# A change to a kernel

A Trainium2 kernel in raw Bass. Each change is traced through the code before it is run; then its result is given, and at the end why.

## The inputs

From the reference program:

~~~python
kernel_name = 'mk_rec_standalone_d1_rec_r8_1fd4c3'
~~~

The reference program's inputs, by name, type and shape:

~~~text
r_candidate_features: float32 [512, 128]
r_history_features: float32 [512, 200, 128]
r_history_length: int32 [512]
L0_rec_Wi: float32 [128, 64]
L0_rec_bi: float32 [64]
L0_rec_Wq: float32 [64, 64]
L0_rec_Wk: float32 [64, 64]
L0_rec_Wv: float32 [64]
L0_rec_W1: float32 [192, 128]
L0_rec_b1: float32 [128]
L0_rec_g1: float32 [128]
L0_rec_be1: float32 [128]
L0_rec_m1: float32 [128]
L0_rec_v1: float32 [128]
L0_rec_W2: float32 [128, 64]
L0_rec_b2: float32 [64]
L0_rec_g2: float32 [64]
L0_rec_be2: float32 [64]
L0_rec_m2: float32 [64]
L0_rec_v2: float32 [64]
L0_rec_W3: float32 [64, 32]
L0_rec_b3: float32 [32]
L0_rec_g3: float32 [32]
L0_rec_be3: float32 [32]
L0_rec_m3: float32 [32]
L0_rec_v3: float32 [32]
L0_rec_Wo: float32 [32, 1]
L0_rec_bo: float32 [1]
~~~

## The kernel

This version passes the check below.

~~~python
from contextlib import ExitStack
import concourse.bass as bass
from concourse import mybir
F32 = mybir.dt.float32
BF16 = mybir.dt.bfloat16
I32 = mybir.dt.int32
ALU = mybir.AluOpType
ACT = mybir.ActivationFunctionType
USERS, SEQ, FEAT, EMB = 512, 200, 128, 64
HID1, HID2, HID3 = 128, 64, 32
BN_EPS = 1e-05
MASKED = -1e30
HALF = USERS // 2
QUADS = HALF // 2
QCOLS = 2 * SEQ
UNITS = QUADS // 2
SB_QUADS = 8
SB_UNITS = SB_QUADS // 2
UNIT_PAIRS = 4
SB_START = (*range(0, UNITS - SB_UNITS, SB_UNITS), UNITS - 4, UNITS - 2, UNITS)
SUPERBLOCKS = len(SB_START) - 1
LAST = SUPERBLOCKS - 1
LOAD_SLOTS = 6
KEPT_SLOTS = 20
HID_SLOTS = 2 * SB_QUADS
DELAY = 7
SCORE_AT = SB_UNITS + 1
SCORED_IN = {SB_START[j] + SCORE_AT: j for j in range(LAST - 1)}
WARMUPS = 8
MORE_WARMUPS = 4
GAP_WARMUPS = 2
COPIES = 3
TILE_ROWS = 8
FREE_AT = UNITS - DELAY
PART_UNITS = FREE_AT
MLP_PARTS = (slice(0, UNIT_PAIRS * PART_UNITS), slice(UNIT_PAIRS * PART_UNITS, HALF))
PARAM_COLS = {}
_at = 0
for _name, _width in (("wi", EMB), ("wiT", FEAT), ("wk2", 2 * EMB), ("wq2", 2 * EMB), ("bi", 1), ("wv", 1),
                      ("keep1", 1), ("keep2", 1), ("row", 1), ("w1", 3 * HID1), ("w2", HID2), ("w3", HID3), ("wo", 1),
                      ("bo", 1), ("b", 3), ("g", 3), ("be", 3), ("m", 3), ("v", 3)):
    PARAM_COLS[_name] = (_at, _width)
    _at += _width
PARAMS = _at
EARLY = PARAM_COLS["w1"][0]
def build(nc, hist_dram, cand_dram, params_dram, lens_dram, out_dram):
    with ExitStack() as ctx:
        def sb(name, shape, dt=F32):
            return ctx.enter_context(nc.sbuf_tensor(name, shape, dt))
        def psum(name, shape):
            return ctx.enter_context(nc.psum_tensor(name, shape, F32))
        def sem(name):
            return ctx.enter_context(nc.semaphore(name))
        params = sb("params", [128, PARAMS])
        def param(name, rows=slice(0, 128)):
            at, width = PARAM_COLS[name]
            return params[rows, at:at + width]
        def key_weights(h):
            at = PARAM_COLS["wk2"][0]
            return params[64 * h:64 * h + 64, at:at + EMB]
        history = sb("history", [128, LOAD_SLOTS, 2, 4, SEQ])
        candT = sb("candT", [128, 2, QUADS, 2])
        row_item = sb("row_item", [128, 2 * TILE_ROWS, EMB])
        warmup = sb("warmup", [128, QCOLS], BF16)
        lens_raw = sb("lens_raw", [128, HALF + SUPERBLOCKS], I32)
        lens = sb("lens", [128, HALF + SUPERBLOCKS])
        pair_len = lens[:, 0:HALF]
        row_len = lens[:, HALF:HALF + SUPERBLOCKS]
        folded = sb("folded", [128, EMB])
        wv_rows = sb("wv_rows", [128, 2, 4, 32])
        cand = sb("cand", [128, HALF])
        query_bias = sb("query_bias", [128, 1])
        query = sb("query", [128, HALF])
        item = sb("item", [128, SEQ])
        spread = sb("spread", [128, 2 * TILE_ROWS, EMB], BF16)
        hidden = sb("hidden", [128, HID_SLOTS, 2, SEQ])
        kept = sb("kept", [128, KEPT_SLOTS, 2, SEQ])
        scratch = sb("scratch", [128, 2, 2, SEQ])
        mask_bias = sb("mask_bias", [128, 2, SEQ])
        scores = sb("scores", [128, 2, SEQ])
        neg_max = sb("neg_max", [128, 2])
        weights = sb("weights", [128, 2, SEQ])
        weight_sum = sb("weight_sum", [128, 2])
        inv_sum = sb("inv_sum", [128, 2])
        part_a = sb("part_a", [128, SEQ], BF16)
        part_b = sb("part_b", [128, SEQ], BF16)
        attn = sb("attn", [128, SEQ])
        rest = sb("rest", [128, SEQ])
        parts = sb("parts", [128, 2, SEQ], BF16)
        hist_sum = sb("hist_sum", [128, HALF])
        attended = sb("attended", [128, HALF])
        bias_columns = sb("bias_columns", [128, HALF])
        average = sb("average", [128, HALF])
        inv_len = sb("inv_len", [128, HALF])
        count = sb("count", [128, HALF])
        bn_scale = sb("bn_scale", [128, 3])
        bn_shift = sb("bn_shift", [128, 3])
        bn_power = sb("bn_power", [128, 3])
        x1 = sb("x1", [HID1, 2, HALF])
        x2 = sb("x2", [HID2, 2, HALF])
        x3 = sb("x3", [HID3, 2, HALF])
        table_loader = sb("table_loader", [1, 1])
        result = sb("result", [1, 2, HALF])
        hist_ps = psum("hist_ps", [128, 2, 512])
        key_ps = psum("key_ps", [128, 2, 512])
        score_ps = psum("score_ps", [128, 2, 512])
        attn_ps = psum("attn_ps", [128, 2, 512])
        w1 = param("w1").rearrange("p (c n) -> p c n", c=3)
        z1 = hist_ps[:, :, 0:HALF]
        z2, z3, z4 = (score_ps[0:n, j % 2, :].rearrange("p (h n) -> p h n", h=2)
                      for n, j in ((HID2, LAST - 1), (HID3, LAST - 1), (1, LAST)))
        def superblock(unit):
            j = sum(start <= unit for start in SB_START) - 1
            return j, unit - SB_START[j]
        def attn_banks(unit):
            return key_ps if unit > FREE_AT and (unit - FREE_AT) % 2 == 1 else attn_ps
        def key_banks(unit):
            return hist_ps if unit == UNITS - 1 else key_ps
        warmup_cleared = sem("warmup_cleared")
        early_landed = sem("early_landed")
        late_landed = sem("late_landed")
        cand_landed = sem("cand_landed")
        lens_landed = sem("lens_landed")
        batch_landed = [sem(f"batch_landed{i}") for i in range(LOAD_SLOTS)]
        first_quad_landed = sem("first_quad_landed")
        item_made = sem("item_made")
        row_item_made = sem("row_item_made")
        spread_made = sem("spread_made")
        wv_steps = sem("wv_steps")
        wv_ready = sem("wv_ready")
        lens_ready = sem("lens_ready")
        folded_product = sem("folded_product")
        folded_ready = sem("folded_ready")
        bias_product = sem("bias_product")
        bias_ready = sem("bias_ready")
        query_product = sem("query_product")
        query_ready = sem("query_ready")
        cand_product = sem("cand_product")
        cand_ready = sem("cand_ready")
        hist_ready = sem("hist_ready")
        masked_summed = sem("masked_summed")
        key_ready = sem("key_ready")
        relu_done = sem("relu_done")
        scored = sem("scored")
        mask_ready = sem("mask_ready")
        max_ready = sem("max_ready")
        exp_done = sem("exp_done")
        inv_ready = sem("inv_ready")
        split_steps = sem("split_steps")
        parts_ready = sem("parts_ready")
        attn_spread = sem("attn_spread")
        attn_summed = sem("attn_summed")
        bn_steps = sem("bn_steps")
        bn_ready = sem("bn_ready")
        count_ready = sem("count_ready")
        inv_len_ready = sem("inv_len_ready")
        mean_steps = sem("mean_steps")
        average_ready = sem("average_ready")
        bias_columns_ready = sem("bias_columns_ready")
        z1_ready = sem("z1_ready")
        x1_ready = sem("x1_ready")
        z2_ready = sem("z2_ready")
        x2_ready = sem("x2_ready")
        z3_ready = sem("z3_ready")
        x3_ready = sem("x3_ready")
        z4_ready = sem("z4_ready")
        result_ready = sem("result_ready")
        result_stored = sem("result_stored")
        block = ctx.enter_context(nc.Block())
        def wait(eng, semaphore, value):
            if value > 0:
                eng.wait_ge(semaphore, value)
        @block.sync
        def _(sp):
            def load(unit):
                wait(sp, hist_ready, 2 * (unit - LOAD_SLOTS + 1))
                slot = unit % LOAD_SLOTS
                sp.dma_start(history[:, slot, :, :, :].rearrange("f h p s -> f (h p s)"),
                             hist_dram[unit, :, :]).then_inc(batch_landed[slot], 16)
            hist_quads = hist_dram[0, :, :].rearrange("f (h p s) -> f h p s", h=2, p=4)
            sp.dma_start(history[:, 0, :, 0:2, :], hist_quads[:, :, 0:2, :]).then_inc(first_quad_landed, 16)
            sp.dma_start(history[:, 0, :, 2:4, :], hist_quads[:, :, 2:4, :]).then_inc(batch_landed[0], 16)
            sp.dma_start(candT[:, :, :, :].rearrange("f h g v -> f (h g v)"), cand_dram).then_inc(cand_landed, 16)
            for unit in range(1, UNITS):
                load(unit)
                if unit == LOAD_SLOTS - 1:
                    sp.dma_start(params[:, EARLY:PARAMS], params_dram[:, EARLY:PARAMS]).then_inc(late_landed, 16)
            sp.wait_ge(result_ready, 2)
            sp.dma_start(out_dram.rearrange("(a n) -> a n", a=1), result[:, :, :].rearrange("a h n -> a (h n)")).then_inc(result_stored, 16)
            sp.wait_ge(result_stored, 16)
        @block.gpsimd
        def _(pool):
            pool.iota(item[:, :], pattern=[[1, SEQ]], base=0, channel_multiplier=0,
                      allow_small_or_imprecise_dtypes=True).then_inc(item_made, 1)
            pool.iota(row_item[:, :, :], pattern=[[1, 2 * TILE_ROWS], [0, EMB]], base=0, channel_multiplier=0,
                      allow_small_or_imprecise_dtypes=True).then_inc(row_item_made, 1)
            pool.memset(wv_rows[:, :, :, :], 0.0).then_inc(wv_steps, 1)
            pool.wait_ge(wv_steps, 1)
            for v in range(2):
                wv_view = wv_rows[:, v, :, :].rearrange("p k (c n) -> p k c n", n=TILE_ROWS)
                for j in range(2):
                    rows = wv_view[64 * j:64 * j + 64, :, 0:COPIES, :]
                    pool.affine_select(out=rows, in_=rows, compare_op=ALU.not_equal, fill=1.0, base=j ^ v,
                                       pattern=[[2, 4], [0, COPIES], [-1, TILE_ROWS]],
                                       channel_multiplier=0).then_inc(wv_steps, 1)
            pool.wait_ge(wv_steps, 5)
            pool.wait_ge(early_landed, 16)
            pool.tensor_scalar(wv_rows[:, :, :, :], wv_rows[:, :, :, :], param("wv"), 1.0, ALU.mult, ALU.mult).then_inc(wv_ready, 1)
            pool.wait_ge(row_item_made, 1)
            pool.tensor_scalar(spread[:, :, :], row_item[:, :, :], param("row"), 1.0,
                               ALU.is_equal, ALU.mult).then_inc(spread_made, 1)
            def mask(j):
                wait(pool, max_ready, j - 1)
                pool.tensor_scalar(mask_bias[:, j % 2, :], item[:, :], row_len[:, j:j + 1], MASKED,
                                   ALU.is_ge, ALU.mult).then_inc(mask_ready, 1)
            def split(j):
                bank = j % 2
                done = 4 * j
                pool.wait_ge(inv_ready, j + 1)
                wait(pool, parts_ready, j)
                pool.tensor_scalar(attn[:, :], weights[:, bank, :], inv_sum[:, bank:bank + 1], 1.0,
                                   ALU.mult, ALU.mult).then_inc(split_steps, 1)
                pool.tensor_scalar(part_a[:, :], weights[:, bank, :], inv_sum[:, bank:bank + 1], param("keep1"),
                                   ALU.mult, ALU.mult).then_inc(split_steps, 1)
                pool.wait_ge(split_steps, done + 2)
                pool.tensor_tensor(rest[:, :], attn[:, :], part_a[:, :], ALU.subtract).then_inc(split_steps, 1)
                pool.wait_ge(split_steps, done + 3)
                pool.tensor_scalar(part_b[:, :], rest[:, :], param("keep2"), 1.0,
                                   ALU.mult, ALU.mult).then_inc(split_steps, 1)
                pool.wait_ge(split_steps, done + 4)
                if j >= 2:
                    pool.wait_ge(attn_spread, SB_START[j - 1])
                pool.tensor_tensor(parts[:, bank, :], rest[:, :], part_b[:, :], ALU.subtract).then_inc(parts_ready, 1)
            def constants():
                pool.wait_ge(late_landed, 16)
                pool.memset(bn_power[:, :], -0.5).then_inc(bn_steps, 1)
                pool.tensor_scalar(bn_scale[:, :], param("v"), BN_EPS, None, ALU.add).then_inc(bn_steps, 1)
                pool.tensor_tensor(bn_shift[:, :], param("b"), param("m"), ALU.subtract).then_inc(bn_steps, 1)
                pool.wait_ge(bn_steps, 3)
                pool.tensor_tensor(bn_scale[:, :], bn_scale[:, :], bn_power[:, :], ALU.pow).then_inc(bn_steps, 1)
                pool.wait_ge(bn_steps, 4)
                pool.tensor_tensor(bn_scale[:, :], bn_scale[:, :], param("g"), ALU.mult).then_inc(bn_steps, 1)
                pool.wait_ge(bn_steps, 5)
                pool.tensor_tensor(bn_shift[:, :], bn_shift[:, :], bn_scale[:, :], ALU.mult).then_inc(bn_steps, 1)
                pool.wait_ge(bn_steps, 6)
                pool.tensor_tensor(bn_shift[:, :], bn_shift[:, :], param("be"), ALU.add).then_inc(bn_ready, 1)
                pool.wait_ge(count_ready, 1)
                pool.tensor_scalar(bias_columns[:, :], count[:, :], 0.0, param("bi"),
                                   ALU.mult, ALU.add).then_inc(bias_columns_ready, 1)
            pool.wait_ge(lens_ready, 1)
            mask(0)
            mask(1)
            pool.tensor_scalar(count[:, :], pair_len, float(SEQ), 0.0, ALU.min, ALU.max).then_inc(count_ready, 1)
            for j in range(SUPERBLOCKS):
                split(j)
                if j + 2 <= LAST:
                    mask(j + 2)
                if j == 1:
                    constants()
        @block.scalar
        def _(act):
            def relu(unit):
                act.wait_ge(key_ready, unit + 1)
                wait(act, scored, unit // SB_UNITS - 1)
                banks = key_banks(unit)
                for at in range(2):
                    g = 2 * unit + at
                    for v in range(2):
                        act.activation(hidden[:, g % HID_SLOTS, v, :], banks[:, v, at * SEQ:(at + 1) * SEQ], ACT.Relu,
                                       bias=query[:, 2 * g + v:2 * g + v + 1]).then_inc(relu_done, 1)
            def exponent(j):
                bank = j % 2
                act.wait_ge(max_ready, j + 1)
                wait(act, parts_ready, j - 1)
                act.activation(weights[:, bank, :], scores[:, bank, :], ACT.Exp, bias=neg_max[:, bank:bank + 1], scale=-1.0,
                               accum_out=weight_sum[:, bank:bank + 1]).then_inc(exp_done, 1)
            def mlp_stage(n, stage):
                pairs = MLP_PARTS[n]
                if stage == 1:
                    act.wait_ge(bn_ready, 1)
                    act.wait_ge(z1_ready, n + 1)
                    act.activation(x1[:, :, pairs], z1[:, :, pairs], ACT.Relu, bias=bn_shift[:, 0:1],
                                   scale=bn_scale[:, 0:1]).then_inc(x1_ready, 1)
                if stage == 2:
                    act.wait_ge(z2_ready, n + 1)
                    act.activation(x2[:, :, pairs], z2[:, :, pairs], ACT.Relu, bias=bn_shift[0:HID2, 1:2],
                                   scale=bn_scale[0:HID2, 1:2]).then_inc(x2_ready, 1)
                if stage == 3:
                    act.wait_ge(z3_ready, n + 1)
                    act.activation(x3[:, :, pairs], z3[:, :, pairs], ACT.Relu, bias=bn_shift[0:HID3, 2:3],
                                   scale=bn_scale[0:HID3, 2:3]).then_inc(x3_ready, 1)
                if stage == 4:
                    act.wait_ge(z4_ready, n + 1)
                    act.activation(result[:, :, pairs], z4[:, :, pairs], ACT.Sigmoid,
                                   bias=param("bo", slice(0, 1))).then_inc(result_ready, 1)
            act.dma_start(params[:, 0:EARLY], params_dram[:, 0:EARLY]).then_inc(early_landed, 16)
            act.dma_start(lens_raw[:, :], lens_dram).then_inc(lens_landed, 16)
            act.wait_ge(bias_product, 1)
            act.activation(query_bias[:, :], attn_ps[:, 1, 0:1], ACT.Copy).then_inc(bias_ready, 1)
            act.wait_ge(query_product, 1)
            act.wait_ge(bias_ready, 1)
            act.activation(query[:, :], attn_ps[:, 0, 0:HALF], ACT.Identity, bias=query_bias[:, 0:1]).then_inc(query_ready, 1)
            act.wait_ge(cand_product, 1)
            act.activation(cand[:, :], score_ps[:, 0, 0:HALF], ACT.Identity, bias=param("bi")).then_inc(cand_ready, 1)
            act.wait_ge(query_ready, 1)
            for unit in range(UNITS):
                if unit + 1 in SCORED_IN:
                    exponent(SCORED_IN[unit + 1])
                relu(unit)
                if unit == UNITS - 2:
                    exponent(LAST - 1)
            exponent(LAST)
            act.activation(table_loader[:, :], param("bo", slice(0, 1)), ACT.Sigmoid)
            mlp_stage(0, 1)
            mlp_stage(0, 2)
            mlp_stage(0, 3)
            mlp_stage(1, 1)
            mlp_stage(1, 2)
            mlp_stage(0, 4)
            mlp_stage(1, 3)
            mlp_stage(1, 4)
        @block.tensor
        def _(pe):
            def keep_busy(bank=1):
                pe.matmul(score_ps[:, bank, 0:QCOLS], warmup[:, 0:128], warmup[:, :], start=True, stop=True)
            def queries():
                for name in ("wk2", "wq2"):
                    product = pe.matmul(attn_ps[:, 1, 0:1], param(name, slice(0, EMB)), param("bi", slice(0, EMB)),
                                        start=(name == "wk2"), stop=(name == "wq2"))
                product.then_inc(bias_product, 1)
                pe.wait_ge(cand_landed, 16)
                pe.wait_ge(folded_ready, 1)
                by_column = attn_ps[:, 0, 0:HALF].rearrange("p (g v) -> p g v", v=2)
                for v in range(2):
                    for j in range(2):
                        product = pe.matmul(by_column[64 * j:64 * j + 64, :, v], folded[:, :], candT[:, j ^ v, :, v],
                                            start=True, stop=True)
                product.then_inc(query_product, 1)
                for h in range(2):
                    product = pe.matmul(score_ps[64 * h:64 * h + 64, 0, 0:HALF], param("wi"),
                                        candT[:, h, :, :].rearrange("f g v -> f (g v)"), start=True, stop=True)
                product.then_inc(cand_product, 1)
            def project(g):
                unit, at = divmod(g, 2)
                slot = unit % LOAD_SLOTS
                if g == 0:
                    pe.wait_ge(first_quad_landed, 16)
                elif at == 0 or g == 1:
                    pe.wait_ge(batch_landed[slot], 16 * (unit // LOAD_SLOTS + 1))
                wait(pe, masked_summed, 2 * (g - 1))
                for h in range(2):
                    product = pe.matmul(hist_ps[64 * h:64 * h + 64, g % 2, 0:QCOLS], param("wi"),
                                        history[:, slot, h, 2 * at:2 * at + 2, :].rearrange("f p s -> f (p s)"),
                                        start=True, stop=True)
                product.then_inc(hist_ready, 1)
            def keys(unit):
                first = 2 * unit % KEPT_SLOTS
                pe.wait_ge(masked_summed, 4 * (unit + 1))
                if unit < UNITS - 1:
                    wait(pe, relu_done, 4 * unit)
                banks = key_banks(unit)
                for j in range(2):
                    for h in range(2):
                        product = pe.matmul(banks[64 * j:64 * j + 64, h ^ j, 0:QCOLS], key_weights(h),
                                            kept[64 * h:64 * h + 64, first:first + 2, h ^ j, :], start=True, stop=True)
                product.then_inc(key_ready, 1)
            def score(j):
                start, end = SB_START[j], SB_START[j + 1]
                pe.wait_ge(relu_done, UNIT_PAIRS * end)
                wait(pe, max_ready, j - 1)
                for k in range(end - start):
                    for c in range(4):
                        quad = (2 * (start + k) + c // 2) % HID_SLOTS
                        product = pe.matmul(score_ps[32 * c:32 * c + 32, j % 2, 0:SEQ], wv_rows[:, c % 2, k, :],
                                            hidden[:, quad, c % 2, :], start=(k == 0), stop=(start + k == end - 1))
                product.then_inc(scored, 1)
            def spread_attn(unit):
                j, k = superblock(unit)
                if k == 0:
                    pe.wait_ge(parts_ready, j + 1)
                if unit == FREE_AT + 1:
                    pe.wait_ge(relu_done, 4 * (UNITS - 1))
                else:
                    wait(pe, attn_summed, UNIT_PAIRS * (unit - 1 if unit > FREE_AT else unit))
                banks = attn_banks(unit)
                for v in range(2):
                    for at in range(2):
                        rows = slice(64 * at, 64 * at + 64)
                        for h in range(2):
                            product = pe.matmul(banks[64 * h:64 * h + 64, at, v * SEQ:(v + 1) * SEQ],
                                                spread[rows, TILE_ROWS * v + 2 * k + h, :], parts[rows, j % 2, :],
                                                start=True, stop=True)
                product.then_inc(attn_spread, 1)
            def mlp_stage(n, stage):
                pairs = MLP_PARTS[n]
                if stage == 0:
                    pe.wait_ge(late_landed, 16)
                    pe.wait_ge(bias_columns_ready, 1)
                    for h in range(2):
                        rows = slice(64 * h, 64 * h + 64)
                        for c, x in ((1, cand), (0, bias_columns)):
                            pe.matmul(z1[:, h, pairs], w1[rows, c, :], x[rows, pairs],
                                      start=(c == 1), stop=False, skip_group_check=True)
                    pe.wait_ge(average_ready, n + 1)
                    for h in range(2):
                        rows = slice(64 * h, 64 * h + 64)
                        pe.matmul(z1[:, h, pairs], w1[rows, 2, :], average[rows, pairs],
                                  start=False, stop=False, skip_group_check=True)
                if stage == 1:
                    pe.wait_ge(attn_summed, pairs.stop)
                    for h in range(2):
                        rows = slice(64 * h, 64 * h + 64)
                        product = pe.matmul(z1[:, h, pairs], w1[rows, 0, :], attended[rows, pairs],
                                            start=False, stop=True, skip_group_check=True)
                    product.then_inc(z1_ready, 1)
                if stage == 2:
                    pe.wait_ge(x1_ready, n + 1)
                    pe.wait_ge(max_ready, LAST)
                    pe.matmul(z2[:, :, pairs], param("w2"), x1[:, :, pairs], start=True, stop=True).then_inc(z2_ready, 1)
                if stage == 3:
                    pe.wait_ge(x2_ready, n + 1)
                    pe.matmul(z3[:, :, pairs], param("w3", slice(0, HID2)), x2[:, :, pairs],
                              start=True, stop=True).then_inc(z3_ready, 1)
                if stage == 4:
                    pe.wait_ge(max_ready, SUPERBLOCKS)
                    pe.wait_ge(x3_ready, n + 1)
                    pe.matmul(z4[:, :, pairs], param("wo", slice(0, HID3)), x3[:, :, pairs],
                              start=True, stop=True).then_inc(z4_ready, 1)
            pe.wait_ge(warmup_cleared, 1)
            for _ in range(WARMUPS):
                keep_busy()
            pe.wait_ge(early_landed, 16)
            pe.matmul(attn_ps[:, 0, 0:EMB], param("wiT", slice(0, EMB)), param("wq2", slice(0, EMB))[:, 0:EMB],
                      start=True, stop=True).then_inc(folded_product, 1)
            for _ in range(MORE_WARMUPS):
                keep_busy()
            for unit in range(UNITS):
                project(2 * unit)
                if unit == 0:
                    for _ in range(GAP_WARMUPS):
                        keep_busy()
                project(2 * unit + 1)
                if unit == 0:
                    queries()
                if unit in SCORED_IN:
                    if unit == SCORE_AT:
                        pe.wait_ge(wv_ready, 1)
                        pe.wait_ge(cand_ready, 1)
                    score(SCORED_IN[unit])
                if unit >= DELAY:
                    if unit == DELAY:
                        pe.wait_ge(spread_made, 1)
                        pe.wait_ge(query_ready, 1)
                    spread_attn(unit - DELAY)
                if unit >= 1:
                    keys(unit - 1)
            first = UNITS - DELAY
            score(LAST - 1)
            keys(UNITS - 1)
            spread_attn(first)
            spread_attn(first + 1)
            score(LAST)
            spread_attn(first + 2)
            mlp_stage(0, 0)
            spread_attn(first + 3)
            mlp_stage(0, 1)
            spread_attn(first + 4)
            mlp_stage(0, 2)
            mlp_stage(1, 0)
            spread_attn(first + 5)
            spread_attn(first + 6)
            mlp_stage(0, 3)
            mlp_stage(1, 1)
            mlp_stage(1, 2)
            mlp_stage(0, 4)
            mlp_stage(1, 3)
            mlp_stage(1, 4)
        @block.vector
        def _(dve):
            def masked_sum(g):
                dve.wait_ge(hist_ready, g + 1)
                wait(dve, attn_summed, 2 * (g - KEPT_SLOTS + 1))
                for u in range(2):
                    col = 2 * g + u
                    dve.scalar_tensor_tensor(out=kept[:, g % KEPT_SLOTS, u, :], in0=item[:, :], scalar=pair_len[:, col:col + 1],
                                             in1=hist_ps[:, g % 2, u * SEQ:(u + 1) * SEQ], op0=ALU.is_lt, op1=ALU.mult,
                                             accum_out=hist_sum[:, col:col + 1]).then_inc(masked_summed, 1)
            def attended_sum(unit, pairs=range(UNIT_PAIRS)):
                dve.wait_ge(attn_spread, unit + 1)
                banks = attn_banks(unit)
                for c in pairs:
                    at, v = divmod(c, 2)
                    q = 2 * unit + at
                    col = UNIT_PAIRS * unit + c
                    wait(dve, attn_summed, col - 3)
                    dve.tensor_tensor_reduce(scratch[:, at, v, :], banks[:, at, v * SEQ:(v + 1) * SEQ], kept[:, q % KEPT_SLOTS, v, :],
                                             1.0, 0.0, ALU.mult, ALU.add, attended[:, col:col + 1]).then_inc(attn_summed, 1)
            def maximum(j):
                bank = j % 2
                dve.wait_ge(scored, j + 1)
                dve.wait_ge(mask_ready, j + 1)
                wait(dve, exp_done, j - 1)
                dve.tensor_tensor_reduce(scores[:, bank, :], score_ps[:, bank, 0:SEQ], mask_bias[:, bank, :], -1.0, 3e38,
                                         ALU.add, ALU.min, neg_max[:, bank:bank + 1]).then_inc(max_ready, 1)
            def invert(j):
                bank = j % 2
                dve.wait_ge(exp_done, j + 1)
                dve.reciprocal(inv_sum[:, bank:bank + 1], weight_sum[:, bank:bank + 1]).then_inc(inv_ready, 1)
            def mean(n):
                pairs = MLP_PARTS[n]
                dve.wait_ge(masked_summed, pairs.stop)
                dve.scalar_tensor_tensor(out=average[:, pairs], in0=count[:, pairs], scalar=param("bi"),
                                         in1=hist_sum[:, pairs], op0=ALU.mult, op1=ALU.add).then_inc(mean_steps, 1)
                dve.wait_ge(mean_steps, 1 + n)
                dve.tensor_tensor(average[:, pairs], average[:, pairs], inv_len[:, pairs],
                                  ALU.mult).then_inc(average_ready, 1)
            dve.memset(warmup[:, :], 0.0).then_inc(warmup_cleared, 1)
            dve.wait_ge(folded_product, 1)
            dve.tensor_copy(folded[:, :], attn_ps[:, 0, 0:EMB]).then_inc(folded_ready, 1)
            dve.wait_ge(lens_landed, 16)
            dve.tensor_copy(lens[:, :], lens_raw[:, :]).then_inc(lens_ready, 1)
            dve.wait_ge(lens_ready, 1)
            dve.wait_ge(item_made, 1)
            for unit in range(UNITS):
                masked_sum(2 * unit)
                masked_sum(2 * unit + 1)
                if unit in SCORED_IN:
                    maximum(SCORED_IN[unit])
                if unit >= DELAY:
                    attended_sum(unit - DELAY, (0, 1, 2))
                if unit in SCORED_IN:
                    invert(SCORED_IN[unit])
                if unit >= DELAY:
                    attended_sum(unit - DELAY, (3,))
                if unit == 3:
                    dve.reciprocal(inv_len[:, :], pair_len).then_inc(inv_len_ready, 1)
                if unit == PART_UNITS + 2:
                    dve.wait_ge(early_landed, 16)
                    dve.wait_ge(count_ready, 1)
                    dve.wait_ge(inv_len_ready, 1)
                    mean(0)
            first = UNITS - DELAY
            maximum(LAST - 1)
            mean(1)
            attended_sum(first, (0, 1))
            invert(LAST - 1)
            attended_sum(first, (2, 3))
            attended_sum(first + 1, (0, 1, 2))
            maximum(LAST)
            attended_sum(first + 1, (3,))
            attended_sum(first + 2, (0, 1))
            invert(LAST)
            attended_sum(first + 2, (2, 3))
            for unit in range(first + 3, UNITS):
                attended_sum(unit)
def kernel(**inputs):
    import numpy as np
    import concourse.bacc as bacc
    from concourse.bass_utils import run_bass_kernel_spmd
    take = {name: np.ascontiguousarray(value) for name, value in inputs.items()}
    hist = take["r_history_features"].reshape(2, UNITS, 4, SEQ, FEAT).transpose(1, 4, 0, 2, 3)
    hist = np.ascontiguousarray(hist).reshape(UNITS, FEAT, 2 * 4 * SEQ)
    cand = take["r_candidate_features"].reshape(2, QUADS, 2, FEAT).transpose(3, 0, 1, 2)
    cand = np.ascontiguousarray(cand).reshape(FEAT, USERS)
    length = take["r_history_length"]
    lens = np.zeros((128, HALF + SUPERBLOCKS), length.dtype)
    lens[0:64, 0:HALF] = length[0:HALF]
    lens[64:128, 0:HALF] = length[HALF:USERS]
    by_unit = length.reshape(2, UNITS, 4).transpose(2, 1, 0)
    rows = np.zeros((4, TILE_ROWS, SUPERBLOCKS), length.dtype)
    for j in range(SUPERBLOCKS):
        block = by_unit[:, SB_START[j]:SB_START[j + 1]].reshape(4, -1)
        rows[:, 0:block.shape[1], j] = block
    row_view = lens[:, HALF:].reshape(4, 32, SUPERBLOCKS)
    for copy in range(COPIES):
        row_view[:, TILE_ROWS * copy:TILE_ROWS * (copy + 1)] = rows
    lens[:, HALF:] = row_view.reshape(128, SUPERBLOCKS)
    params = np.zeros((128, PARAMS), np.float32)
    def put(name, value, column=0, halves=1):
        at = PARAM_COLS[name][0] + column
        value = value.reshape(value.shape[0], -1)
        n, width = value.shape
        for h in range(halves):
            params[64 * h:64 * h + n, at:at + width] = value
    put("wi", take["L0_rec_Wi"])
    put("wiT", take["L0_rec_Wi"].T)
    for name, source in (("wk2", "Wk"), ("wq2", "Wq")):
        for copy in range(2):
            put(name, take[f"L0_rec_{source}"], copy * EMB, halves=2)
    for name, source in (("bi", "bi"), ("wv", "Wv")):
        put(name, take[f"L0_rec_{source}"], halves=2)
    row_copy = np.arange(128) % 32 // TILE_ROWS
    put("keep1", (row_copy >= 1).astype(np.float32))
    put("keep2", (row_copy >= 2).astype(np.float32))
    put("row", np.where(row_copy < COPIES, np.arange(128) // 32 % 2 * TILE_ROWS + np.arange(128) % TILE_ROWS, -1).astype(np.float32))
    for c in range(3):
        put("w1", take["L0_rec_W1"][EMB * c:EMB * (c + 1)], c * HID1, halves=2)
    put("w2", take["L0_rec_W2"])
    put("w3", take["L0_rec_W3"])
    put("wo", take["L0_rec_Wo"])
    put("bo", take["L0_rec_bo"])
    for layer in range(3):
        for name in ("b", "g", "be", "m", "v"):
            put(name, take[f"L0_rec_{name}{layer + 1}"], layer)
    nc = bacc.Bacc("TRN2", target_bir_lowering=False, num_devices=1)
    arrays = {"history_dram": hist, "candidates_dram": cand, "parameters_dram": params, "lengths_dram": lens}
    aps = [nc.dram_tensor(name, a.shape, mybir.dt.from_np(a.dtype), kind="ExternalInput").ap()
           for name, a in arrays.items()]
    out = nc.dram_tensor("probability", (USERS,), F32, kind="ExternalOutput").ap()
    build(nc, *aps, out)
    return run_bass_kernel_spmd(nc, [arrays], core_ids=[0]).results[0]["probability"]
~~~

## The check

Each version is built for the chip and then run in the instruction-level simulator with its race detector on. The run must end, and the outputs must be finite and agree with the reference within bounds. A version can fail by a data race, a semaphore race, a deadlock, NaN or inf, wrong values, a read of memory that it has not written, or a refusal by the build. The simulator fills memory that was never written with NaN and refuses most reads of bytes that still belong to an earlier tile.

## Change 1, to the kernel above

~~~diff
--- before.py
+++ after.py
@@ -17,6 +17,7 @@
 SB_QUADS = 8
 SB_UNITS = SB_QUADS // 2
 UNIT_PAIRS = 4
+HIST_BANKS = 3
 SB_START = (*range(0, UNITS - SB_UNITS, SB_UNITS), UNITS - 4, UNITS - 2, UNITS)
 SUPERBLOCKS = len(SB_START) - 1
 LAST = SUPERBLOCKS - 1
@@ -24,6 +25,7 @@
 KEPT_SLOTS = 20
 HID_SLOTS = 2 * SB_QUADS
 DELAY = 7
+SCORE_FIRST = True
 SCORE_AT = SB_UNITS + 1
 SCORED_IN = {SB_START[j] + SCORE_AT: j for j in range(LAST - 1)}
 WARMUPS = 8
@@ -101,21 +103,21 @@
         x3 = sb("x3", [HID3, 2, HALF])
         table_loader = sb("table_loader", [1, 1])
         result = sb("result", [1, 2, HALF])
-        hist_ps = psum("hist_ps", [128, 2, 512])
+        hist_ps = psum("hist_ps", [128, HIST_BANKS, 512])
         key_ps = psum("key_ps", [128, 2, 512])
-        score_ps = psum("score_ps", [128, 2, 512])
+        score_ps = psum("score_ps", [128, 512])
         attn_ps = psum("attn_ps", [128, 2, 512])
         w1 = param("w1").rearrange("p (c n) -> p c n", c=3)
-        z1 = hist_ps[:, :, 0:HALF]
-        z2, z3, z4 = (score_ps[0:n, j % 2, :].rearrange("p (h n) -> p h n", h=2)
-                      for n, j in ((HID2, LAST - 1), (HID3, LAST - 1), (1, LAST)))
+        z1 = hist_ps[:, 0:2, 0:HALF]
+        z2, z3, z4 = (bank.rearrange("p (h n) -> p h n", h=2)
+                      for bank in (hist_ps[0:HID2, 2, :], hist_ps[0:HID3, 2, :], score_ps[0:1, :]))
         def superblock(unit):
             j = sum(start <= unit for start in SB_START) - 1
             return j, unit - SB_START[j]
         def attn_banks(unit):
             return key_ps if unit > FREE_AT and (unit - FREE_AT) % 2 == 1 else attn_ps
         def key_banks(unit):
-            return hist_ps if unit == UNITS - 1 else key_ps
+            return hist_ps[:, 0:2, :] if unit == UNITS - 1 else key_ps
         warmup_cleared = sem("warmup_cleared")
         early_landed = sem("early_landed")
         late_landed = sem("late_landed")
@@ -301,7 +303,7 @@
             act.wait_ge(bias_ready, 1)
             act.activation(query[:, :], attn_ps[:, 0, 0:HALF], ACT.Identity, bias=query_bias[:, 0:1]).then_inc(query_ready, 1)
             act.wait_ge(cand_product, 1)
-            act.activation(cand[:, :], score_ps[:, 0, 0:HALF], ACT.Identity, bias=param("bi")).then_inc(cand_ready, 1)
+            act.activation(cand[:, :], score_ps[:, 0:HALF], ACT.Identity, bias=param("bi")).then_inc(cand_ready, 1)
             act.wait_ge(query_ready, 1)
             for unit in range(UNITS):
                 if unit + 1 in SCORED_IN:
@@ -321,8 +323,14 @@
             mlp_stage(1, 4)
         @block.tensor
         def _(pe):
-            def keep_busy(bank=1):
-                pe.matmul(score_ps[:, bank, 0:QCOLS], warmup[:, 0:128], warmup[:, :], start=True, stop=True)
+            def keep_busy():
+                pe.matmul(score_ps[:, 0:QCOLS], warmup[:, 0:128], warmup[:, :], start=True, stop=True)
+            def part_row_tiles(unit):
+                if unit == 1:
+                    pe.wait_ge(query_ready, 1)
+                for h in range(2):
+                    pe.matmul(attn_ps[64 * h:64 * h + 64, 1, 0:SEQ], warmup[64:128, 0:64], warmup[64:128, 0:SEQ],
+                              start=True, stop=True)
             def queries():
                 for name in ("wk2", "wq2"):
                     product = pe.matmul(attn_ps[:, 1, 0:1], param(name, slice(0, EMB)), param("bi", slice(0, EMB)),
@@ -337,22 +345,29 @@
                                             start=True, stop=True)
                 product.then_inc(query_product, 1)
                 for h in range(2):
-                    product = pe.matmul(score_ps[64 * h:64 * h + 64, 0, 0:HALF], param("wi"),
+                    product = pe.matmul(score_ps[64 * h:64 * h + 64, 0:HALF], param("wi"),
                                         candT[:, h, :, :].rearrange("f g v -> f (g v)"), start=True, stop=True)
                 product.then_inc(cand_product, 1)
-            def project(g):
-                unit, at = divmod(g, 2)
-                slot = unit % LOAD_SLOTS
-                if g == 0:
-                    pe.wait_ge(first_quad_landed, 16)
-                elif at == 0 or g == 1:
-                    pe.wait_ge(batch_landed[slot], 16 * (unit // LOAD_SLOTS + 1))
-                wait(pe, masked_summed, 2 * (g - 1))
-                for h in range(2):
-                    product = pe.matmul(hist_ps[64 * h:64 * h + 64, g % 2, 0:QCOLS], param("wi"),
-                                        history[:, slot, h, 2 * at:2 * at + 2, :].rearrange("f p s -> f (p s)"),
-                                        start=True, stop=True)
-                product.then_inc(hist_ready, 1)
+            def projected(r):
+                if r < QUADS:
+                    unit, at = divmod(r, 2)
+                    if r == 0:
+                        pe.wait_ge(first_quad_landed, 16)
+                    elif at == 0 or r == 1:
+                        pe.wait_ge(batch_landed[unit % LOAD_SLOTS], 16 * (unit // LOAD_SLOTS + 1))
+                    wait(pe, masked_summed, 2 * (r - HIST_BANKS + 1))
+                for half in range(2):
+                    g = r - half
+                    if not 0 <= g < QUADS:
+                        continue
+                    unit, at = divmod(g, 2)
+                    rows = slice(64 * half, 64 * half + 64)
+                    for h in range(2):
+                        product = pe.matmul(hist_ps[64 * h:64 * h + 64, g % HIST_BANKS, 0:QCOLS], param("wi", rows),
+                                            history[rows, unit % LOAD_SLOTS, h, 2 * at:2 * at + 2, :].rearrange("f p s -> f (p s)"),
+                                            start=(half == 0), stop=(half == 1), skip_group_check=True)
+                if r >= 1:
+                    product.then_inc(hist_ready, 1)
             def keys(unit):
                 first = 2 * unit % KEPT_SLOTS
                 pe.wait_ge(masked_summed, 4 * (unit + 1))
@@ -367,11 +382,11 @@
             def score(j):
                 start, end = SB_START[j], SB_START[j + 1]
                 pe.wait_ge(relu_done, UNIT_PAIRS * end)
-                wait(pe, max_ready, j - 1)
+                wait(pe, max_ready, j)
                 for k in range(end - start):
                     for c in range(4):
                         quad = (2 * (start + k) + c // 2) % HID_SLOTS
-                        product = pe.matmul(score_ps[32 * c:32 * c + 32, j % 2, 0:SEQ], wv_rows[:, c % 2, k, :],
+                        product = pe.matmul(score_ps[32 * c:32 * c + 32, 0:SEQ], wv_rows[:, c % 2, k, :],
                                             hidden[:, quad, c % 2, :], start=(k == 0), stop=(start + k == end - 1))
                 product.then_inc(scored, 1)
             def spread_attn(unit):
@@ -415,7 +430,6 @@
                     product.then_inc(z1_ready, 1)
                 if stage == 2:
                     pe.wait_ge(x1_ready, n + 1)
-                    pe.wait_ge(max_ready, LAST)
                     pe.matmul(z2[:, :, pairs], param("w2"), x1[:, :, pairs], start=True, stop=True).then_inc(z2_ready, 1)
                 if stage == 3:
                     pe.wait_ge(x2_ready, n + 1)
@@ -435,25 +449,32 @@
             for _ in range(MORE_WARMUPS):
                 keep_busy()
             for unit in range(UNITS):
-                project(2 * unit)
+                projected(2 * unit)
                 if unit == 0:
                     for _ in range(GAP_WARMUPS):
                         keep_busy()
-                project(2 * unit + 1)
+                elif unit < DELAY:
+                    part_row_tiles(unit)
+                else:
+                    if unit == DELAY:
+                        pe.wait_ge(spread_made, 1)
+                    spread_attn(unit - DELAY)
+                projected(2 * unit + 1)
                 if unit == 0:
                     queries()
-                if unit in SCORED_IN:
+                if SCORE_FIRST and unit in SCORED_IN:
                     if unit == SCORE_AT:
                         pe.wait_ge(wv_ready, 1)
                         pe.wait_ge(cand_ready, 1)
                     score(SCORED_IN[unit])
-                if unit >= DELAY:
-                    if unit == DELAY:
-                        pe.wait_ge(spread_made, 1)
-                        pe.wait_ge(query_ready, 1)
-                    spread_attn(unit - DELAY)
                 if unit >= 1:
                     keys(unit - 1)
+                if not SCORE_FIRST and unit in SCORED_IN:
+                    if unit == SCORE_AT:
+                        pe.wait_ge(wv_ready, 1)
+                        pe.wait_ge(cand_ready, 1)
+                    score(SCORED_IN[unit])
+            projected(QUADS)
             first = UNITS - DELAY
             score(LAST - 1)
             keys(UNITS - 1)
@@ -483,7 +504,7 @@
                 for u in range(2):
                     col = 2 * g + u
                     dve.scalar_tensor_tensor(out=kept[:, g % KEPT_SLOTS, u, :], in0=item[:, :], scalar=pair_len[:, col:col + 1],
-                                             in1=hist_ps[:, g % 2, u * SEQ:(u + 1) * SEQ], op0=ALU.is_lt, op1=ALU.mult,
+                                             in1=hist_ps[:, g % HIST_BANKS, u * SEQ:(u + 1) * SEQ], op0=ALU.is_lt, op1=ALU.mult,
                                              accum_out=hist_sum[:, col:col + 1]).then_inc(masked_summed, 1)
             def attended_sum(unit, pairs=range(UNIT_PAIRS)):
                 dve.wait_ge(attn_spread, unit + 1)
@@ -500,7 +521,7 @@
                 dve.wait_ge(scored, j + 1)
                 dve.wait_ge(mask_ready, j + 1)
                 wait(dve, exp_done, j - 1)
-                dve.tensor_tensor_reduce(scores[:, bank, :], score_ps[:, bank, 0:SEQ], mask_bias[:, bank, :], -1.0, 3e38,
+                dve.tensor_tensor_reduce(scores[:, bank, :], score_ps[:, 0:SEQ], mask_bias[:, bank, :], -1.0, 3e38,
                                          ALU.add, ALU.min, neg_max[:, bank:bank + 1]).then_inc(max_ready, 1)
             def invert(j):
                 bank = j % 2
@@ -522,16 +543,19 @@
             dve.wait_ge(lens_ready, 1)
             dve.wait_ge(item_made, 1)
             for unit in range(UNITS):
+                if unit >= 1:
+                    masked_sum(2 * unit - 1)
+                if unit >= DELAY:
+                    attended_sum(unit - DELAY, (0, 1))
                 masked_sum(2 * unit)
-                masked_sum(2 * unit + 1)
-                if unit in SCORED_IN:
+                if SCORE_FIRST and unit in SCORED_IN:
                     maximum(SCORED_IN[unit])
                 if unit >= DELAY:
-                    attended_sum(unit - DELAY, (0, 1, 2))
+                    attended_sum(unit - DELAY, (2, 3))
+                if not SCORE_FIRST and unit in SCORED_IN:
+                    maximum(SCORED_IN[unit])
                 if unit in SCORED_IN:
                     invert(SCORED_IN[unit])
-                if unit >= DELAY:
-                    attended_sum(unit - DELAY, (3,))
                 if unit == 3:
                     dve.reciprocal(inv_len[:, :], pair_len).then_inc(inv_len_ready, 1)
                 if unit == PART_UNITS + 2:
@@ -539,6 +563,7 @@
                     dve.wait_ge(count_ready, 1)
                     dve.wait_ge(inv_len_ready, 1)
                     mean(0)
+            masked_sum(QUADS - 1)
             first = UNITS - DELAY
             maximum(LAST - 1)
             mean(1)
~~~

### Trace

1. The hunks, in order.
   - Constants `HIST_BANKS = 3` and `SCORE_FIRST = True` are added.
   - PSUM: `hist_ps` gets 3 banks, `score_ps` becomes one bank, z2 and z3 move to hist bank 2, z4 stays in `score_ps`, and `key_banks` returns a slice.
   - ACT: the `cand` read loses its bank index.
   - PE: `keep_busy` targets the one score bank, and `part_row_tiles` is new on `attn_ps` bank 1.
   - PE: `project` becomes `projected`, with K split into two 64-row halves one quad apart.
   - PE: `score` waits `max_ready` j, and z2 loses its `max_ready` wait.
   - PE loop: `spread_attn` moves between the two projections, and `projected(QUADS)` follows the loop.
   - DVE: hist banks go modulo 3, `maximum` reads the single bank, the loop is reordered, and `masked_sum(QUADS - 1)` follows it.

2. Constants: UNITS = 64 and QUADS = 128. SB_START is 0, 4, ..., 56, 60, 62, 64, so SUPERBLOCKS = 17 and LAST = 16. SCORED_IN maps 5, 9, ..., 61 to j = 0..14, and FREE_AT = 57. PSUM holds 3 + 2 + 1 + 2 = 8 banks, exactly the eight of a partition. `score_ps` is 512 fp32, one bank. The z2 view (64 x 512 as 2 x 256) fits bank 2.

3. Does `hist_ready` count finished quads? r = 0 runs only half 0 of quad 0 and does not increment. r = 1 runs half 0 of quad 1, then half 1 of quad 0, and increments to 1. r = 64 finishes quad 63, giving 64. r = 128 skips half 0, since `0 <= g < QUADS` fails, and finishes 127, giving 128. `masked_sum(g)` waits g + 1, which is the completion of half 1 of g. Half 0 came earlier on TensorE, whose matmuls complete in program order.

4. Could a projection overwrite an unread hist bank? `wait(pe, masked_summed, 2 * (r - HIST_BANKS + 1))` gives 2 at r = 3, meaning quad 0 was read, and quad 0 held bank 0. At r = 127 it is 250, meaning quads through 124 were read; 124 % 3 = 1 = 127 % 3. Half 1 goes to bank (r-1)%3, opened a step earlier and not yet readable. The banks under PE and the one DVE reads therefore differ.

5. Does accumulation survive the interleaving? Half 0 has `start=True`, which clears the bits of its bank and written quadrants, then sets its columns. Half 1 of the same quad has `start=False` on the same columns. Between them only the next quad's half 0 clears bits, in another bank. The Trainium skill's PSUM page makes the clear bank-local, so the sum is over all 128 features. `wi` and history both have 128 rows, so `param("wi", rows)` at 64 is written.

6. Do halves from row tiles 0 and 64 collide in one bank × quadrant? The order is half0(g), half1(g-1), other matmuls, half0(g+1), half1(g). Half0(g+1) occupies the same row and column tiles as half0(g), so it follows it. The Trainium skill's TensorE page says matmuls start and end in program order, hence half1(g) starts after half0(g+1) has started. Extra matmuls also lie between: `keep_busy` in unit 0, `part_row_tiles` in units 1..6, `spread_attn` after that, and queries or keys between units, with keys(62) before `projected(128)`. The overlap is excluded by that chain.

7. Is `part_row_tiles` legal? It writes bank 1 of `attn_ps` from rows 64:128 of the zeroed `warmup`, after `warmup_cleared`. At unit 1 it waits `query_ready`, whose ACT instruction followed `bias_ready`; both ACT readers of `attn_ps` are done. The removed `query_ready` wait at unit 7 is covered by this one. `spread_attn` also puts `at = 1` (rows 64) in bank 1, so the row tile stays the same there.

8. History loads: `load(6)` waits hist_ready 2, quads 0 and 1 complete in both halves. `load(63)` waits 116, quads through 115, which is unit 57, the same slot 3. Half 1 at r = 2u reads unit u-1, whose slot cannot be reloaded before its quads are counted. `projected(2)` needs only batch 1, so no cycle arises with `load(6)`.

9. Single score bank. Warmups end before `queries` writes cand columns on the same engine; score(0) waits `cand_ready`. score(1) waits max_ready 1, so maximum(0) has read the bank. score(16) waits 16, maximum(15).

10. Could the loop deadlock? Take u = 9, j = 1. PE order: projected(18), spread(2), projected(19), score(1), keys(8). DVE order: masked_sum(17), attended(2; 0,1), masked_sum(18), maximum(1), attended(2; 2,3), invert(1). projected(18) waits 32, quads 0..15, already summed. spread(2) waits attn_summed 8, from u = 8. score(1) waits relu_done 32, from keys(7), issued in u = 8, and max_ready 1. keys(8) waits masked_summed 36, quads through 17, the first DVE item. ACT waits exponent(1) on max_ready 2 and then does relu(8). Every wait points backwards. At u = 7, spread(0) needs parts_ready 1; invert(0) was in u = 5.

11. The tail. DVE ends u = 63 with attended(56), fed by spread(56). It then runs masked_sum(127) on hist_ready 128, giving masked_summed 256. PE score(15) needs relu_done 248, reached through keys(61), and max_ready 15. maximum(15) follows masked_sum(127) on DVE. keys(63) waits 256, so hist banks 0 and 1 are free. ACT runs relu(62), exponent(15) on max_ready 16, then relu(63). spread(58) needs relu_done 252, and score(16) needs 256 and max_ready 16. None waits on later work of its own queue.

12. Is the removed z2 wait missed? Bank 2 last held quad 125, read before masked_summed 256, which keys(63) awaited on PE. Part 1 of z2 waits x1_ready 2, which ACT posts after its stage (0,3) read of z3. z3 part 0 waits x2_ready 1, and z3 part 1 waits x2_ready 2. z4 keeps `max_ready` 17, so `score_ps` has been read. The second part's z1 start clears bits only after mlp_stage(0,2) has waited x1_ready 1.

13. The kept slots: masked_sum(2u-1) waits attn_summed 4u-40, attended through unit u-11, while DVE has finished u-8. mean(0) at u = 59 needs masked_summed 228 and 238 is done; mean(1) needs 256, after masked_sum(127). These close.

14. The riskiest access is half 1 accumulating from row tile 64 onto row tile 0's partial sum, closed by the intervening half 0 and the in-order matmuls. The remaining doubt is how strictly the checker treats row tiles. The forecast is a pass.

Verdict before the run: it passes the check (chance of passing: 82 in 100).

### Result

The version failed with a data race.

~~~text
PsumBankConflict: PSUM bank conflict (core 0): PE WRITE(hist_ps) and the earlier PE WRITE(hist_ps) both use PSUM bank 0, partitions 0-31, and nothing orders them: the earlier instruction is PE instruction #14 and engine PE is only synchronized with PE instructions through #0. PSUM collision: two Tensor Engine matmuls from different row tiles (stationary operands at SBUF partitions 0 and 64, tiling mode 64x64) write the same PSUM bank quadrant (partitions 0-63 and 0-63) without ordering. The PE array runs different row tiles of one tiling mode concurrently; on trn2 this is NRT error 1004 (PSUM_COLLISION) at 4 or more fp32 columns per matmul and silently wrong sums at 1-2 columns.
Prior Instruction I-909 :  PE Matmult wait:S[first_quad_landed]>=16 out=[dt.float32@hist_ps_set:[[1536, 64], [1, 400]]] in=[dt.float32@history_set:[[9600, 64], [1, 400]], dt.float32@params_set:[[950, 64], [1, 64]]] start_tensor_calc=True stop_tensor_calc=False tile_size=(64, 64) tile_position=(0, 0) 
Current Instruction I-916 :  PE Matmult out=[dt.float32@hist_ps_set:[[1536, 64], [1, 400]]] in=[dt.float32@history_set+614400:[[9600, 64], [1, 400]], dt.float32@params_set+60800:[[950, 64], [1, 64]]] start_tensor_calc=False stop_tensor_calc=True tile_size=(64, 64) tile_position=(64, 0) 
~~~

## Trying a fix

The message sets two TensorE writes of `hist_ps` bank 0 against each other: I-909, `projected(0)` half 0 at tile (0, 0), and I-916, `projected(1)` half 1 of quad 0 at tile (64, 0). TensorE has waited for its own work only through #0; I-909 is #14. Splitting K under `for half in range(2)` set this off. Step 6 errs: in-order starts and ends do not keep two row tiles out of one bank and quadrant, and half 0 of quad 1 or `keep_busy` supplies no wait. `hist_ready` is first posted by half 1 of quad 0 itself, so it cannot help for these two instructions. A repair that keeps the two row tiles in one bank must show half 0 complete before half 1 of its quad. A count posted by half 0 and awaited at the next step does so for every quad and keeps the split.

~~~diff
--- before.py
+++ after.py
@@ -141,4 +141,5 @@
         cand_ready = sem("cand_ready")
         hist_ready = sem("hist_ready")
+        half_done = sem("half_done")
         masked_summed = sem("masked_summed")
         key_ready = sem("key_ready")
@@ -357,4 +358,5 @@
                         pe.wait_ge(batch_landed[unit % LOAD_SLOTS], 16 * (unit // LOAD_SLOTS + 1))
                     wait(pe, masked_summed, 2 * (r - HIST_BANKS + 1))
+                wait(pe, half_done, r)
                 for half in range(2):
                     g = r - half
@@ -367,4 +369,6 @@
                                             history[rows, unit % LOAD_SLOTS, h, 2 * at:2 * at + 2, :].rearrange("f p s -> f (p s)"),
                                             start=(half == 0), stop=(half == 1), skip_group_check=True)
+                    if half == 0:
+                        product.then_inc(half_done, 1)
                 if r >= 1:
                     product.then_inc(hist_ready, 1)
~~~

Before step r, `half_done` has had r increments, from quads 0 to r-1, so half 1 of r-1 follows its finished half 0. Later increments come after the wait; the last step waits 128 of 128, so no deadlock arises. Reuse of a bank is already ordered through `masked_summed`, and `part_row_tiles` keeps row tile 64 in its bank. One semaphore is added. A fault hidden behind the first conflict remains possible, but none shows in the tail. Chance of passing: 88 in 100.

The patched version passed the check.

The run confirms that a counted wait on half 0 satisfies the check; the patched version was not run on a chip. The patch cures the fault and keeps the split. Its wait also stands before quad r's half 0, which needs no such order, so the possible overlap with quad r - 1's half 0 is given up. By the counts, the wait would suffice before half 1 alone. The `part_row_tiles` hunk was not tested alone.

## Why change 1 failed

The deciding rule comes from the message and from the Trainium skill's PSUM page: different row tiles may not access one PSUM bank at the same time, and software must synchronize them.

Before the change, `project` contracted all 128 features in one matmul with `start=True, stop=True`, so no second row tile wrote the same output.

Chip: an overlap there gives error 1004, by the page and the message. Whether the two `keep_busy` matmuls and quad 1's half 0 keep this pair apart was not tried on a chip.

The trace in hindsight. Step 6 went wrong. It found the right pair and then dismissed it: "half1(g) starts after half0(g+1) has started. ... The overlap is excluded by that chain." The chain gives order of starts. It assumed that when a later matmul on the same tile starts, the earlier one has finished writing. The TensorE page says that one matmul's drain overlaps the next one's fill, and that matmuls of different row tiles run concurrently.

The printed code showed the lack: half 0 at r = 0 has no `then_inc`, since the only increment sits under `if r >= 1:`, after half 1.

Step 14 repeated this closure and left the checker's treatment as a doubt. Step 3's reliance on program-order completion serves the DVE read, but it does not license two overlapping writers. Step 5's "only the next quad's half 0 clears bits" is too narrow: `keep_busy`, `part_row_tiles`, `spread_attn`, `queries`, `score` and `keys` also issue `start=True` matmuls in between, but into banks of other tensors, so its conclusion on the bits holds. The counts in steps 3, 4, 8, 10 and 13 hold on recount.

To carry over. When two matmuls from different row tiles of one tiling mode write the same PSUM bank and quadrant, whether or not they add into one sum, look for a wait that puts the first one's completion before the second, directly or through another engine; queue order and matmuls issued in between are not such a wait.
